# A change to a kernel

A Trainium2 kernel in Tile for eight cores. Each change is traced through the code before it is run; then its result is given, and at the end why.

## The inputs

From the reference program:

~~~python
kernel_name = 'mk_conv_attn_hybrid_d2_conv_nchw256_r2_8e67aa'
~~~

The reference program's inputs, by name, type and shape, before any split over the cores:

~~~text
x: bfloat16 [2, 128, 32, 32]
L0_conv_gn_weight: bfloat16 [128]
L0_conv_gn_bias: bfloat16 [128]
L0_conv_qkv_weight: bfloat16 [384, 128]
L0_conv_out_weight: bfloat16 [128, 128]
L0_conv_out_bias: bfloat16 [128]
L1_attn_Wk: bfloat16 [128, 128]
L1_attn_bk: bfloat16 [128]
L1_attn_Wq: bfloat16 [128, 128]
L1_attn_bq: bfloat16 [128]
L1_attn_Wv: bfloat16 [128, 128]
L1_attn_bv: bfloat16 [128]
L1_attn_Wr: bfloat16 [128, 128]
L1_attn_br: bfloat16 [128]
L1_ffn_Wr: bfloat16 [128, 8]
L1_ffn_br: bfloat16 [8]
L1_ffn_ln_g: bfloat16 [8, 128]
L1_ffn_ln_b: bfloat16 [8, 128]
L1_ffn_W1: bfloat16 [8, 128, 512]
L1_ffn_b1: bfloat16 [8, 512]
L1_ffn_W2: bfloat16 [8, 512, 128]
L1_ffn_b2: bfloat16 [8, 128]
~~~

## The kernel

This version passes the check below.

~~~python
import math
import ml_dtypes
import numpy as np
import concourse.bass as bass
from concourse import mybir
AF = mybir.ActivationFunctionType
ALU = mybir.AluOpType
AX = mybir.AxisListType
BF = mybir.dt.bfloat16
F32 = mybir.dt.float32
I32 = mybir.dt.int32
RG = [list(range(8))]
EPS = 1e-5
SAFE = 1e30
HALF_BITS = int(np.float32(0.5).view(np.int32))
def input_shard_spec():
    return {}
def kernel(tc, ins, outs):
    nc = tc.nc
    out = outs[0]
    PE, ACT, DVE, POOL, SP = (mybir.EngineType.PE, mybir.EngineType.Activation, mybir.EngineType.DVE,
                              mybir.EngineType.Pool, mybir.EngineType.SP)
    eye = np.eye(128, dtype=np.float32)
    hmask = np.kron(np.eye(8), np.ones((16, 16))).astype(np.float32)
    one0 = np.zeros((128, 128), np.float32)
    one0[0, :] = 1.0
    cb = np.concatenate([eye, np.ones((128, 128), np.float32), one0, hmask], axis=1)
    cbf_d = nc.inline_tensor(cb.astype(ml_dtypes.bfloat16), name="cbf")
    gmask = np.kron(np.eye(16), np.full((8, 8), 1.0 / 8)).astype(np.float32)
    hm4 = np.kron(np.eye(4), np.ones((32, 1))).astype(np.float32)
    cfm = np.concatenate([gmask, hm4, hm4 / math.sqrt(128.0), np.full((128, 2), -0.5, np.float32), np.full((128, 1), EPS, np.float32),
                          np.full((128, 5), 1.0, np.float32)], axis=1)
    cf_d = nc.inline_tensor(cfm, name="cf32")
    esel = np.zeros((128, 2, 128), np.float32)
    for e in range(8):
        esel[32 * (e % 4) + e, e // 4, :] = 1.0 / 128
    esel_d = nc.inline_tensor(esel.reshape(128, 256).astype(ml_dtypes.bfloat16), name="esel")
    with (
        tc.sbuf_pool(name="const", bufs=1) as cp,
        tc.sbuf_pool(name="work", bufs=2) as wp,
        tc.psum_pool(name="psT", bufs=4) as psT,
        tc.psum_pool(name="psM", bufs=4) as psM,
        tc.manual_schedule(engines={PE, ACT, DVE, POOL}),
    ):
        def mm_tile(shape, dt=F32):
            return psM.tile(shape, dt, name="mm", tag="mm")
        def bank(shape):
            return psT.tile(shape, F32, name="t", tag="t")
        def nosync(a, b):
            tc.add_manual_dep(a.ins, b.ins.name,
                              mybir.DependencyInfo(mybir.DependencyClass.NoSync, mybir.DependencyReason.DATA),
                              reason="engine order")
        x_sb = [cp.tile([128, 1024], BF, name=f"x{b}") for b in range(2)]
        xv = ins["x"][:].rearrange("b c h w -> b c (h w)")
        cbf = cp.tile([128, 512], BF, name="cbf_sb")
        qkvw = cp.tile([128, 3, 128], BF, name="qkvw")
        rows = cp.tile([32, 128], BF, name="rows")
        rows2 = cp.tile([32, 128], BF, name="rows2")
        row0 = cp.tile([128, 2, 128], BF, name="row0")
        cf = cp.tile([128, 144], F32, name="cf_sb")
        wsm = cp.tile([128, 5, 128], BF, name="wsm")
        w1_sb = cp.tile([128, 8, 512], BF, name="w1_sb")
        w2_sb = cp.tile([128, 8, 512], BF, name="w2_sb")
        xo = cp.tile([128, 2, 128], BF, name="xo")
        esl = cp.tile([128, 2, 128], BF, name="esl")
        b1_sb = cp.tile([128, 512], BF, name="b1_sb")
        wr_sb = cp.tile([128, 8], BF, name="wr_sb")
        fbr = cp.tile([128, 8], BF, name="fbr")
        b2_sb = cp.tile([8, 128], BF, name="b2_sb")
        ez = [cp.tile([128, 4, 2, 48], BF, name=f"ez{b}") for b in range(2)]
        va = [cp.tile([128, 8, 17], BF, name=f"va{b}") for b in range(2)]
        identf = cp.tile([128, 128], F32, name="identf")
        wrf = cp.tile([128, 8], F32, name="wrf")
        V = [cp.tile([128, 8, 4, 33], BF, name=f"v{b}") for b in range(2)]
        ident, onesb, one0b = cbf[:, 0:128], cbf[:, 128:256], cbf[:, 256:384]
        hmask3 = cbf[:, 384:512].rearrange("p (h v) -> p h v", h=8)
        gmaskf, hm4f, hinv, mhalf, epst = cf[:, 0:128], cf[:, 128:132], cf[:, 132:136], cf[:, 136:138], cf[:, 138:139]
        onesf = cf[:, 139:140]
        nc.sync.dma_start(out=x_sb[0][:], in_=xv[0])
        nc.scalar.dma_start(out=cbf[:, 0:128], in_=cbf_d[:, 0:128])
        nc.scalar.dma_start(out=qkvw[:], in_=ins["L0_conv_qkv_weight"][:].rearrange("(t p) c -> p t c", p=128))
        nc.scalar.preload_act_table_set("natural_log_exp_and_others")
        zz = cp.tile([128, 640], BF, name="zz")
        nc.vector.memset(zz[:], 0.0)
        def spin(n):
            w = bank([128, 512])
            for _ in range(n):
                nc.tensor.matmul(w[:], lhsT=zz[:, 0:128], rhs=zz[:, 128:640], start=True, stop=True)
        nc.vector.memset(rows[:], 0.0)
        nc.vector.memset(rows2[:], 0.0)
        nc.vector.memset(row0[:], 0.0)
        nc.sync.dma_start(out=cf[:], in_=cf_d[:])
        for i, n in enumerate(["L0_conv_gn_weight", "L0_conv_gn_bias"]):
            nc.sync.dma_start(out=rows[i : i + 1, :], in_=ins[n][:].unsqueeze(0))
        nc.sync.dma_start(out=x_sb[1][:], in_=xv[1])
        nc.sync.dma_start(out=cbf[:, 128:512], in_=cbf_d[:, 128:512])
        for i, n in enumerate(["L0_conv_out_weight", "L1_attn_Wk", "L1_attn_Wq", "L1_attn_Wv", "L1_attn_Wr"]):
            nc.sync.dma_start(out=wsm[:, i, :], in_=ins[n][:])
        nc.sync.dma_start(out=rows2[8:16, :], in_=ins["L1_ffn_ln_g"][:])
        nc.sync.dma_start(out=rows2[16:24, :], in_=ins["L1_ffn_ln_b"][:])
        nc.sync.dma_start(out=wr_sb[:], in_=ins["L1_ffn_Wr"][:])
        nc.sync.dma_start(out=fbr[:], in_=ins["L1_ffn_br"][:].unsqueeze(0).broadcast_to([128, 8]))
        nc.sync.dma_start(out=b2_sb[:], in_=ins["L1_ffn_b2"][:])
        nc.sync.dma_start(out=esl[:].rearrange("p e t -> p (e t)"), in_=esel_d[:])
        for g in range(4):
            nc.sync.dma_start(out=b1_sb[32 * g : 32 * g + 8, :], in_=ins["L1_ffn_b1"][:])
        for hf in range(2):
            nc.sync.dma_start(out=w1_sb[:, 4 * hf : 4 * hf + 4, :],
                              in_=ins["L1_ffn_W1"][4 * hf : 4 * hf + 4].rearrange("e d h -> d e h"))
        for hf in range(2):
            nc.sync.dma_start(out=w2_sb[:, 4 * hf : 4 * hf + 4, :].rearrange("p e (hc d) -> p e hc d", hc=4),
                              in_=ins["L1_ffn_W2"][4 * hf : 4 * hf + 4].rearrange("e (p hc) d -> p e hc d", hc=4))
        pid = nc.gpsimd.partition_id()
        for i, n in enumerate(["L1_attn_br", "L1_attn_bv"]):
            nc.gpsimd.dma_start(out=rows2[i : i + 1, :], in_=ins[n][:].unsqueeze(0))
        nc.gpsimd.dma_start(out=row0[0:1, 0, :], in_=ins["L0_conv_out_bias"][:].unsqueeze(0))
        nc.gpsimd.dma_start(out=row0[0:1, 1, :], in_=ins["L1_attn_bq"][:].unsqueeze(0))
        for b in range(2):
            nc.gpsimd.tensor_copy(
                out=xo[:, b, :].unsqueeze(2),
                in_=x_sb[b][:].rearrange("p (d j) -> p d j", j=8)[:, :, bass.ds(pid, 1)])
        for b in range(2):
            nc.gpsimd.memset(V[b][:, :, :, 32:33], 1.0)
            nc.gpsimd.memset(ez[b][:], 0.0)
            nc.gpsimd.memset(va[b][:, :, 16:17], 1.0)
        nc.gpsimd.tensor_copy(out=identf[:], in_=ident)
        etile = cp.tile([128, 8], F32, name="etile")
        nc.gpsimd.memset(etile[:], math.e)
        def pool_late():
            nc.gpsimd.tensor_copy(out=wrf[:], in_=wr_sb[:])
        wqkvT = cp.tile([128, 3, 128], BF, name="wqkvT")
        cols = cp.tile([128, 32], F32, name="cols")
        gbb = cp.tile([128, 1], BF, name="gbb")
        beta = cp.tile([128, 2], F32, name="beta")
        def s_w1():
            pt = mm_tile([128, 3, 128], BF)
            for t in range(3):
                nc.tensor.transpose(pt[:, t, :], qkvw[:, t, :], ident)
            nc.scalar.activation(
                out=wqkvT[:].rearrange("c t (n i) -> c n t i", n=4),
                in_=pt[:].rearrange("c t p -> c (t p)").rearrange("c (n t i) -> c n t i", n=4, t=3),
                func=AF.Copy)
            yield
            pt = mm_tile([128, 32], BF)
            nc.tensor.transpose(pt[:], rows[:], ident[0:32, 0:32])
            nc.vector.tensor_copy(out=cols[:], in_=pt[:])
            nc.vector.tensor_copy(out=gbb[:], in_=cols[:, 1:2])
            yield
            pt = mm_tile([128, 2])
            nc.tensor.matmul(pt[:, 0:1], lhsT=wqkvT[:, 0, :], rhs=gbb[:], start=True, stop=True)
            nc.tensor.matmul(pt[:, 1:2], lhsT=wqkvT[:, 2, :], rhs=gbb[:], start=True, stop=True)
            nc.vector.tensor_copy(out=beta[:, 0:2], in_=pt[:])
            yield
        K, Q, XN, PAY, ON, T1, PKQ, ALLP, QT, R2 = ([None, None] for _ in range(10))
        bad = cp.tile([128, 2], F32, name="bad")
        zr = [cp.tile([128, 4], F32, name=f"zr{b}") for b in range(2)]
        PT = [cp.tile([128, 8, 4, 128], BF, name=f"pT{b}") for b in range(2)]
        JUNK = cp.tile([128, 2, 1024], BF, name="junk")
        def s_gn(b):
            mv = wp.tile([128, 2], F32, name="gmv")
            gs = wp.tile([128, 5], F32, name="gs")
            nc.scalar.activation(out=JUNK[:, 0, :], in_=x_sb[b][:], func=AF.Square, accum_out=mv[:, 1:2])
            if b == 1:
                yield
            nc.vector.tensor_scalar(out=JUNK[:, 1, :], in0=x_sb[b][:], scalar1=1.0, scalar2=0.0, op0=ALU.mult, op1=ALU.add,
                                    accum_out=mv[:, 0:1])
            yield
            pg = mm_tile([128, 2])
            nc.tensor.matmul(pg[:], lhsT=gmaskf, rhs=mv[:], start=True, stop=True)
            yield
            nc.vector.tensor_scalar(out=gs[:, 0:2], in0=pg[:], scalar1=1.0 / 1024, scalar2=None, op0=ALU.mult)
            nc.vector.scalar_tensor_tensor(out=gs[:, 2:3], in0=gs[:, 0:1], scalar=gs[:, 0:1], in1=gs[:, 1:2],
                                           op0=ALU.mult, op1=ALU.subtract)
            xno = wp.tile([128, 128], BF, name="xno")
            xn = wp.tile([128, 1024], BF, name="xn")
            q = wp.tile([128, 4, 128], BF, name="q")
            k = wp.tile([128, 1024], BF, name="k")
            K[b], Q[b], XN[b] = k, q, xn
            parts = ((xno[:], xo[:, b, :], 0), (xn[:, 0:512], x_sb[b][:, 0:512], 1), (xn[:, 512:1024], x_sb[b][:, 512:1024], 1))
            if b == 0:
                nc.scalar.activation(out=gs[:, 3:4], in_=gs[:, 2:3], func=AF.Ln, scale=-1.0, bias=epst)
                nc.scalar.activation(out=gs[:, 3:4], in_=gs[:, 3:4], func=AF.Exp, scale=-0.5)
                yield
                nc.vector.tensor_mul(out=gs[:, 3:4], in0=gs[:, 3:4], in1=cols[:, 0:1])
                for o, i, w in parts:
                    nc.vector.tensor_scalar(out=o, in0=i, scalar1=gs[:, 0:1], scalar2=gs[:, 3:4], op0=ALU.subtract, op1=ALU.mult)
            else:
                nc.gpsimd.tensor_scalar(out=gs[:, 3:4], in0=gs[:, 2:3], scalar1=-1.0, scalar2=EPS, op0=ALU.mult, op1=ALU.add)
                nc.gpsimd.tensor_tensor(out=gs[:, 3:4], in0=gs[:, 3:4], in1=mhalf[:, 0:1], op=ALU.pow)
                nc.gpsimd.tensor_tensor(out=gs[:, 3:4], in0=gs[:, 3:4], in1=cols[:, 0:1], op=ALU.mult)
                nc.gpsimd.tensor_scalar(out=gs[:, 4:5], in0=gs[:, 0:1], scalar1=gs[:, 3:4], scalar2=-1.0, op0=ALU.mult, op1=ALU.mult)
                nc.gpsimd.tensor_scalar(out=parts[1][0], in0=parts[1][1], scalar1=gs[:, 3:4], scalar2=gs[:, 4:5], op0=ALU.mult, op1=ALU.add)
                yield
                for o, i, w in (parts[0], parts[2]):
                    nc.vector.tensor_scalar(out=o, in0=i, scalar1=gs[:, 3:4], scalar2=gs[:, 4:5], op0=ALU.mult, op1=ALU.add)
                yield
            ps = []
            for o, i, w in parts[:2]:
                p = mm_tile([128, 512 if w else 128])
                nc.tensor.matmul(p[:], lhsT=wqkvT[:, w, :], rhs=o, start=True, stop=True)
                ps.append(p)
            if b == 0:
                nc.scalar.activation(out=k[:, 0:512], in_=ps[1][:], func=AF.Copy)
            nc.vector.scalar_tensor_tensor(out=q[:], in0=ps[0][:].unsqueeze(1).broadcast_to([128, 4, 128]), scalar=beta[:, 0:1],
                                           in1=hinv.unsqueeze(2).broadcast_to([128, 4, 128]), op0=ALU.add, op1=ALU.mult)
            if b == 1:
                nc.vector.tensor_copy(out=k[:, 0:512], in_=ps[1][:])
            yield
            p = mm_tile([128, 512])
            nc.tensor.matmul(p[:], lhsT=wqkvT[:, 1, :], rhs=xn[:, 512:1024], start=True, stop=True)
            yield
            if b == 0:
                nc.scalar.activation(out=k[:, 512:1024], in_=p[:], func=AF.Copy)
            else:
                nc.vector.tensor_copy(out=k[:, 512:1024], in_=p[:])
            yield
        def s_v(b):
            xn, v = XN[b], V[b]
            for i in range(2):
                pv = mm_tile([128, 4, 128])
                for t in range(4):
                    kt = 4 * i + t
                    nc.tensor.matmul(pv[:, t, :], lhsT=xn[:, 128 * kt : 128 * kt + 128], rhs=wqkvT[:, 2, :],
                                     start=True, stop=True)
                nc.vector.tensor_copy(out=v[:, 4 * i : 4 * i + 4, :, 0:32], in_=pv[:].rearrange("p t (h d) -> p t h d", h=4))
                yield
        def s_t(b):
            k, q = K[b], Q[b]
            for kt in range(8):
                t = bank([128, 4, 128])
                nc.tensor.matmul(t[:], lhsT=k[:, 128 * kt : 128 * kt + 128], rhs=q[:], start=True, stop=True)
                nc.scalar.activation(out=PT[b][:, kt, :, :], in_=t[:], func=AF.Exp)
                yield
        def pv_mm(po, pt_sb, v, kts):
            for kt in kts:
                for h in range(4):
                    nc.tensor.matmul(po[:, h, :], lhsT=pt_sb[:, kt, h, :], rhs=v[:, kt, h, :],
                                     start=(kt == 0 and h == 0), stop=(kt == 7 and h == 3))
        def normalise(po, on, check=None):
            rc = wp.tile([128, 4], F32, name="rc")
            nc.vector.reciprocal(rc[:].unsqueeze(2), po[:, :, 32:33])
            nc.vector.tensor_tensor(out=on[:], in0=po[:, :, 0:32], in1=rc[:].unsqueeze(2).broadcast_to([128, 4, 32]), op=ALU.mult)
            if check is not None:
                nc.vector.tensor_tensor(out=check[:].unsqueeze(2), in0=po[:, :, 32:33], in1=rc[:].unsqueeze(2), op=ALU.max)
        def s_pv(b):
            po = mm_tile([128, 4, 33])
            for i in range(2):
                pv_mm(po, PT[b], V[b], range(4 * i, 4 * i + 4))
                yield
            on = wp.tile([128, 4, 32], BF, name="on")
            normalise(po, on, zr[b])
            ON[b] = on
            yield
        def attn_safe(b, on, sx):
            k, v, q = K[b], V[b], Q[b]
            mpad = wp.tile([128, 4, 32], F32, name="mpad", bufs=1)
            nc.vector.memset(mpad[:], 0.0)
            mh = wp.tile([128, 4, 2], F32, name="mh", bufs=1)
            for h in range(4):
                for i in range(2):
                    nc.tensor.matmul(sx[:], lhsT=q[32 * h : 32 * h + 32, h, :], rhs=k[32 * h : 32 * h + 32, 512 * i : 512 * i + 512],
                                     start=True, stop=True)
                    nc.vector.tensor_reduce(out=mh[:, h, i : i + 1], in_=sx[:], axis=AX.X, op=ALU.max, negate=True)
            nc.vector.tensor_tensor(out=mpad[:, :, 0:1], in0=mh[:, :, 0:1], in1=mh[:, :, 1:2], op=ALU.min)
            nc.tensor.transpose(sx[:, 0:128], mpad[:].rearrange("p h i -> p (h i)"), identf[:])
            mT = wp.tile([128, 128], BF, name="mT", bufs=1)
            nc.vector.tensor_copy(out=mT[:], in_=sx[:, 0:128])
            pt_sb = wp.tile([128, 8, 4, 128], BF, name="pT2", bufs=1)
            t = sx[:].rearrange("p (j q) -> p j q", j=4)
            for h in range(4):
                for i in range(2):
                    nc.tensor.matmul(t, lhsT=onesb[32 * h : 32 * h + 1, :],
                                     rhs=mT[32 * h : 32 * h + 1, :].unsqueeze(1).broadcast_to([1, 4, 128]),
                                     start=True, stop=False)
                    for j in range(4):
                        kt = 4 * i + j
                        nc.tensor.matmul(t[:, j, :], lhsT=k[32 * h : 32 * h + 32, 128 * kt : 128 * kt + 128],
                                         rhs=q[32 * h : 32 * h + 32, h, :], start=False, stop=(j == 3))
                    nc.scalar.activation(out=pt_sb[:, 4 * i : 4 * i + 4, h, :], in_=t, func=AF.Exp)
            po = sx[:, 0:132].rearrange("p (h d) -> p h d", h=4)
            pv_mm(po, pt_sb, v, range(8))
            normalise(po, on)
        wsmT = cp.tile([128, 5, 128], BF, name="wsmT")
        cols2 = cp.tile([128, 32], F32, name="cols2")
        bvb = cp.tile([128, 1], BF, name="bvb")
        dconst = cp.tile([128, 1], F32, name="dconst")
        gd = cp.tile([128, 8], F32, name="gd")
        M = cp.tile([128, 8, 128], BF, name="M")
        wt = cp.tile([128, 8, 512], BF, name="wt")
        woT, wkT, wrT = wsmT[:, 0, :], wsmT[:, 1, :], wsmT[:, 4, :]
        wkqvT = wsmT[:, 1:4, :]
        def s_w2():
            pt = mm_tile([128, 5, 128], BF)
            for t in range(5):
                nc.tensor.transpose(pt[:, t, :], wsm[:, t, :], ident)
            nc.vector.tensor_copy(out=wsmT[:], in_=pt[:])
            yield
            pt = mm_tile([128, 32], BF)
            nc.tensor.transpose(pt[:], rows2[:], ident[0:32, 0:32])
            nc.vector.tensor_copy(out=cols2[:], in_=pt[:])
            nc.vector.tensor_copy(out=bvb[:], in_=cols2[:, 1:2])
            nc.gpsimd.tensor_tensor(out=gd[:], in0=cols2[:, 16:24], in1=cols2[:, 8:16], op=ALU.subtract)
            nc.gpsimd.tensor_scalar(out=gd[:], in0=gd[:], scalar1=1.0 / 128, scalar2=1.0, op0=ALU.mult, op1=ALU.mult)
            for e in range(8):
                nc.gpsimd.tensor_scalar(out=M[:, e, :], in0=ident, scalar1=cols2[:, 8 + e : 9 + e], scalar2=gd[:, e : e + 1],
                                        op0=ALU.mult, op1=ALU.add)
            yield
            pt = mm_tile([128, 1])
            nc.tensor.matmul(pt[:], lhsT=wrT, rhs=bvb[:], start=True, stop=True)
            nc.vector.tensor_add(out=dconst[:], in0=pt[:], in1=cols2[:, 0:1])
            yield
        def s_wf():
            for r in range(2):
                pw = [bank([128, 512]) for _ in range(4)]
                for g in range(4):
                    nc.tensor.matmul(pw[g][:], lhsT=esl[32 * g : 32 * g + 8, r, :], rhs=b1_sb[32 * g : 32 * g + 8, :],
                                     start=True, stop=False)
                yield
                for g in range(4):
                    e = 4 * r + g
                    nc.tensor.matmul(pw[g][:], lhsT=M[:, e, :], rhs=w1_sb[:, e, :], start=False, stop=True)
                    nc.scalar.activation(out=wt[:, e, :], in_=pw[g][:], func=AF.Copy)
                    yield
        def s_chain(b, safe=False):
            pot = mm_tile([128, 128], BF)
            nc.tensor.transpose(pot[:], ON[b][:].rearrange("p h d -> p (h d)"), ident)
            p1 = mm_tile([128, 128])
            nc.tensor.matmul(p1[:], lhsT=xo[:, b, :], rhs=ident, start=True, stop=False)
            nc.tensor.matmul(p1[:], lhsT=one0b, rhs=row0[:, 0, :], start=False, stop=False)
            oT = wp.tile([128, 128], BF, name="oT")
            nc.vector.tensor_scalar(out=oT[:], in0=pot[:], scalar1=beta[:, 1:2], scalar2=None, op0=ALU.add)
            yield
            nc.tensor.matmul(p1[:], lhsT=oT[:], rhs=woT, start=False, stop=True)
            st = wp.tile([128, 6], F32, name="st1")
            nc.vector.bn_stats(st[:], p1[:])
            mv = wp.tile([128, 2], F32, name="mv1")
            nc.vector.bn_aggr(mv[:], st[:])
            rs = wp.tile([128, 1], F32, name="rs1")
            t1 = wp.tile([128, 128], F32, name="t1")
            T1[b] = t1
            if b == 1:
                nc.scalar.activation(out=rs[:], in_=mv[:, 1:2], func=AF.Ln, bias=epst)
                nc.scalar.activation(out=rs[:], in_=rs[:], func=AF.Exp, scale=-0.5)
            else:
                nc.vector.tensor_scalar(out=rs[:], in0=mv[:, 1:2], scalar1=EPS, scalar2=None, op0=ALU.add)
                nc.gpsimd.tensor_tensor(out=rs[:], in0=rs[:], in1=mhalf[:, 0:1], op=ALU.pow)
                nc.vector.tensor_scalar(out=t1[:], in0=p1[:], scalar1=dconst[:, 0:1], scalar2=None, op0=ALU.add)
            yield
            tn = wp.tile([128, 128], BF, name="tn")
            nc.vector.tensor_scalar(out=tn[:], in0=p1[:], scalar1=mv[:, 0:1], scalar2=rs[:, 0:1], op0=ALU.subtract, op1=ALU.mult)
            if b == 1:
                nc.scalar.activation(out=t1[:], in_=p1[:], func=AF.Identity, bias=dconst[:, 0:1])
            yield
            pkT = mm_tile([128, 128])
            pkq = mm_tile([128, 3, 128])
            nc.tensor.matmul(pkq[:], lhsT=tn[:], rhs=wkqvT, start=True, stop=False)
            nc.tensor.matmul(pkq[:, 1, :], lhsT=one0b, rhs=row0[:, 1, :], start=False, stop=not safe)
            PKQ[b] = pkq
            pay = wp.tile([128, 18], F32, name="pay")
            if safe:
                pkT = mm_tile([128, 128])
                nc.tensor.matmul(pkT[:], lhsT=wkT, rhs=tn[:], start=True, stop=True)
                nm = wp.tile([128, 1], BF, name="nm")
                nc.vector.tensor_reduce(out=nm[:], in_=pkT[:], axis=AX.X, op=ALU.max, negate=True)
                dg = wp.tile([128, 128], BF, name="dg")
                nc.vector.tensor_scalar(out=dg[:], in0=ident, scalar1=nm[:, 0:1], scalar2=None, op0=ALU.mult)
                nc.tensor.matmul(pkq[:, 0, :], lhsT=onesb, rhs=dg[:], start=False, stop=True)
                nc.vector.tensor_copy(out=pay[:, 17:18], in_=nm[:])
            nc.vector.tensor_copy(out=va[b][:, :, 0:16], in_=pkq[:, 2, :].rearrange("p (h v) -> p h v", h=8))
            if not safe:
                nc.vector.tensor_reduce(out=pay[:, 17:18], in_=zr[b][:], axis=AX.X, op=ALU.max)
            yield
            nc.scalar.activation(out=ez[b][:, :, :, 0:16],
                                 in_=pkq[:, 0, :].rearrange("p (q s i) -> p q s i", q=4, s=2), func=AF.Exp)
            ezf = ez[b][:].rearrange("p q s i -> p (q s i)")
            pc = mm_tile([128, 17])
            for s in range(2):
                for qd in range(4):
                    nc.tensor.matmul(pc[32 * qd : 32 * qd + 32, :], lhsT=ezf[:, 96 * qd + 32 * s : 96 * qd + 32 * s + 32],
                                     rhs=va[b][:, 2 * qd + s, :], start=(s == 0), stop=(s == 1))
            nc.vector.tensor_copy(out=pay[:, 0:17], in_=pc[:])
            ALLP[b] = xchg(pay)
            yield
        def xchg(pay):
            allp = wp.tile([128, 8, 18], F32, name="allp")
            with tc.collective(replica_groups=RG, shared_outs=[allp[:]], sems=1) as cc:
                (recv,) = cc.sems
                cc.remote_dma_broadcast_einops(allp[:], pay[:], remote_sem=recv, repeat="R p f -> S p R f")
                cc.wait_inc(recv, 16, acquire=[allp[:]])
            return allp
        def s_q(b):
            pkq = PKQ[b]
            qm = wp.tile([128, 8], F32, name="qm")
            q3 = pkq[:, 1, :].rearrange("p (h c) -> p h c", h=8)
            nc.vector.tensor_reduce(out=qm[:].unsqueeze(2), in_=q3, axis=AX.X, op=ALU.max)
            qe = wp.tile([128, 8, 16], F32, name="qe")
            nc.vector.tensor_tensor(out=qe[:], in0=q3, in1=qm[:].unsqueeze(2).broadcast_to([128, 8, 16]), op=ALU.subtract)
            nc.scalar.activation(out=qe[:], in_=qe[:], func=AF.Exp)
            yield
            qs = wp.tile([128, 8], F32, name="qs")
            nc.vector.tensor_reduce(out=qs[:].unsqueeze(2), in_=qe[:], axis=AX.X, op=ALU.add)
            nc.vector.reciprocal(qs[:], qs[:])
            qn = wp.tile([128, 8, 16], BF, name="qn")
            nc.vector.tensor_tensor(out=qn[:], in0=qe[:], in1=qs[:].unsqueeze(2).broadcast_to([128, 8, 16]), op=ALU.mult)
            yield
            pqt = mm_tile([128, 128], BF)
            nc.tensor.transpose(pqt[:], qn[:].rearrange("p h c -> p (h c)"), ident)
            qT = wp.tile([128, 128], BF, name="qT")
            nc.vector.tensor_copy(out=qT[:], in_=pqt[:])
            QT[b] = qT
            yield
        def s_b(b, safe=False):
            allp, qT, t1 = ALLP[b], QT[b], T1[b]
            cs = wp.tile([128, 18], F32, name="cs")
            if safe:
                nM = wp.tile([128, 1], F32, name="nM")
                nc.vector.tensor_reduce(out=nM[:], in_=allp[:, :, 17], axis=AX.X, op=ALU.min)
                w = wp.tile([128, 8], F32, name="w")
                nc.vector.tensor_scalar(out=w[:], in0=allp[:, :, 17], scalar1=-1.0, scalar2=nM[:, 0:1], op0=ALU.mult, op1=ALU.add)
                nc.scalar.activation(out=w[:], in_=w[:], func=AF.Exp)
                cw = wp.tile([128, 8, 17], F32, name="cw")
                nc.vector.tensor_tensor(out=cw[:], in0=allp[:, :, 0:17], in1=w[:].unsqueeze(2).broadcast_to([128, 8, 17]), op=ALU.mult)
                nc.vector.tensor_reduce(out=cs[:, 0:17].unsqueeze(2), in_=cw[:].rearrange("p s v -> p v s"), axis=AX.X, op=ALU.add)
            else:
                nc.vector.tensor_reduce(out=cs[:].unsqueeze(2), in_=allp[:].rearrange("p s v -> p v s"), axis=AX.X, op=ALU.add)
            rz = wp.tile([128, 1], F32, name="rz")
            nc.vector.reciprocal(rz[:], cs[:, 16:17])
            cblk = wp.tile([128, 8, 16], BF, name="cblk")
            nc.vector.scalar_tensor_tensor(out=cblk[:], in0=cs[:, 0:16].unsqueeze(1).broadcast_to([128, 8, 16]), scalar=rz[:, 0:1],
                                           in1=hmask3, op0=ALU.mult, op1=ALU.mult)
            if not safe:
                nc.gpsimd.tensor_tensor(out=bad[:, b : b + 1], in0=cs[:, 16:17], in1=rz[:], op=ALU.add)
                nc.gpsimd.tensor_tensor(out=bad[:, b : b + 1], in0=bad[:, b : b + 1], in1=cs[:, 17:18], op=ALU.add)
            yield
            pa = mm_tile([128, 128])
            nc.tensor.matmul(pa[:], lhsT=cblk[:].rearrange("p h v -> p (h v)"), rhs=qT[:], start=True, stop=True)
            a_sb = wp.tile([128, 128], BF, name="a_sb")
            nc.vector.tensor_copy(out=a_sb[:], in_=pa[:])
            yield
            po2 = mm_tile([128, 128])
            nc.tensor.matmul(po2[:], lhsT=wrT, rhs=a_sb[:], start=True, stop=True)
            t2 = wp.tile([128, 128], F32, name="t2")
            nc.vector.tensor_add(out=t2[:], in0=po2[:], in1=t1[:])
            st = wp.tile([128, 6], F32, name="st2")
            nc.vector.bn_stats(st[:], t2[:])
            mv = wp.tile([128, 2], F32, name="mv2")
            nc.vector.bn_aggr(mv[:], st[:])
            ve = wp.tile([128, 2], F32, name="ve2")
            nc.vector.tensor_scalar(out=ve[:, 0:1], in0=mv[:, 1:2], scalar1=1.0 + EPS, scalar2=EPS * EPS, op0=ALU.mult, op1=ALU.add)
            nc.vector.tensor_scalar(out=ve[:, 1:2], in0=mv[:, 1:2], scalar1=1.0, scalar2=EPS, op0=ALU.mult, op1=ALU.add)
            sc = wp.tile([128, 2], F32, name="sc2")
            if b == 0:
                nc.scalar.activation(out=sc[:], in_=ve[:], func=AF.Ln)
                nc.scalar.activation(out=sc[:], in_=sc[:], func=AF.Exp, scale=-0.5)
            else:
                nc.gpsimd.tensor_tensor(out=sc[:, 0:1], in0=ve[:, 0:1], in1=mhalf[:, 0:1], op=ALU.pow)
                nc.gpsimd.tensor_tensor(out=sc[:, 1:2], in0=ve[:, 1:2], in1=mhalf[:, 0:1], op=ALU.pow)
            yield
            xf = wp.tile([128, 128], BF, name="xf")
            nc.vector.tensor_scalar(out=xf[:], in0=t2[:], scalar1=mv[:, 0:1], scalar2=sc[:, 0:1], op0=ALU.subtract, op1=ALU.mult)
            pxt = mm_tile([128, 128], BF)
            nc.tensor.transpose(pxt[:], xf[:], ident)
            u = wp.tile([128, 128], F32, name="u")
            nc.vector.tensor_scalar(out=u[:], in0=t2[:], scalar1=mv[:, 0:1], scalar2=sc[:, 1:2], op0=ALU.subtract, op1=ALU.mult)
            xT = wp.tile([128, 128], BF, name="xT")
            nc.vector.tensor_scalar(out=xT[:], in0=pxt[:], scalar1=1.0, scalar2=None, op0=ALU.add)
            R2[b] = [t2, u, xT, None, None]
            yield
        def s_r(b):
            t2, u = R2[b][:2]
            put = mm_tile([128, 128])
            nc.tensor.transpose(put[:], u[:], identf[:])
            uT = wp.tile([128, 128], F32, name="uT")
            nc.vector.tensor_copy(out=uT[:], in_=put[:])
            yield
            pl = mm_tile([128, 8])
            nc.tensor.matmul(pl[:], lhsT=uT[:], rhs=wrf[:], start=True, stop=True)
            L = wp.tile([128, 8], F32, name="L")
            nc.vector.tensor_add(out=L[:], in0=pl[:], in1=fbr[:])
            top = wp.tile([128, 8], F32, name="top")
            nc.vector.max(top[:], L[:])
            nb = wp.tile([128, 1], F32, name="nb")
            nc.vector.tensor_scalar(out=nb[:], in0=top[:, 0:1], scalar1=top[:, 1:2], scalar2=-0.5, op0=ALU.add, op1=ALU.mult)
            mk = wp.tile([128, 8], F32, name="mk")
            nc.vector.tensor_scalar(out=mk[:], in0=L[:], scalar1=top[:, 1:2], scalar2=0.5, op0=ALU.is_ge, op1=ALU.mult)
            th = wp.tile([128, 8], F32, name="th")
            nc.scalar.activation(out=th[:], in_=L[:], func=AF.Tanh, bias=nb[:, 0:1])
            yield
            g = wp.tile([128, 8], F32, name="g")
            nc.vector.scalar_tensor_tensor(out=g[:], in0=th[:], scalar=1.0, in1=mk[:], op0=ALU.add, op1=ALU.mult)
            R2[b][3] = g
            pgt = mm_tile([8, 128])
            nc.tensor.transpose(pgt[:], g[:], identf[:])
            gT = wp.tile([8, 128], BF, name="gT")
            nc.vector.tensor_copy(out=gT[:], in_=pgt[:])
            yield
            pb = mm_tile([128, 128])
            nc.tensor.matmul(pb[:], lhsT=gT[:], rhs=b2_sb[:], start=True, stop=True)
            acc = wp.tile([128, 128], F32, name="acc")
            nc.vector.tensor_add(out=acc[:], in0=pb[:], in1=t2[:])
            R2[b][4] = acc
            yield
        HB = {}
        def s_up(b):
            xT = R2[b][2]
            for e in range(8):
                ph = bank([128, 4, 128])
                for hc in range(4):
                    nc.tensor.matmul(ph[:, hc, :], lhsT=wt[:, e, :].rearrange("c (p hc) -> c hc p", hc=4)[:, hc, :], rhs=xT[:],
                                     start=True, stop=True)
                hb = wp.tile([128, 4, 128], BF, name="hb", bufs=6)
                nc.scalar.activation(out=hb[:], in_=ph[:], func=AF.Gelu)
                HB[b, e] = hb
                yield
        OB = [None, None]
        def s_dn(b):
            for e in range(8):
                g, acc = R2[b][3:5]
                py = mm_tile([128, 128])
                for hc in range(4):
                    nc.tensor.matmul(py[:], lhsT=HB[b, e][:, hc, :], rhs=w2_sb[:, e, 128 * hc : 128 * hc + 128],
                                     start=(hc == 0), stop=(hc == 3))
                if e < 7:
                    nc.vector.scalar_tensor_tensor(out=acc[:], in0=py[:], scalar=g[:, e : e + 1], in1=acc[:], op0=ALU.mult, op1=ALU.add)
                else:
                    ob = wp.tile([128, 128], BF, name="ob")
                    nc.vector.scalar_tensor_tensor(out=ob[:], in0=py[:], scalar=g[:, e : e + 1], in1=acc[:], op0=ALU.mult, op1=ALU.add)
                    OB[b] = ob
                yield
        def s_out(b):
            pf = mm_tile([128, 128], BF)
            nc.tensor.transpose(pf[:], OB[b][:], ident)
            fin = wp.tile([128, 128], BF, name="fin")
            nc.vector.tensor_copy(out=fin[:], in_=pf[:])
            allx = wp.tile([128, 8, 128], BF, name="allx")
            with tc.collective(replica_groups=RG, shared_outs=[allx[:]], sems=1) as cc:
                (recv,) = cc.sems
                cc.remote_dma_broadcast_einops(allx[:], fin[:], remote_sem=recv, repeat="R p f -> S p R f")
                cc.wait_inc(recv, 16, acquire=[allx[:]])
            yield
            fo = wp.tile([128, 128, 8], BF, name="fo")
            od = out[b].rearrange("c h w -> c (h w)")
            for i in range(2):
                o, a = fo[:, 64 * i : 64 * i + 64, :].rearrange("p d j -> p j d"), allx[:, :, 64 * i : 64 * i + 64]
                if i == 0 or b == 0:
                    nc.vector.tensor_copy(out=o, in_=a)
                else:
                    nc.scalar.activation(out=o, in_=a, func=AF.Copy)
                nc.sync.dma_start(out=od[:, 512 * i : 512 * i + 512], in_=fo[:, 64 * i : 64 * i + 64, :].rearrange("p d j -> p (d j)"))
            yield
        def s_flag():
            pf = mm_tile([1, 2])
            nc.tensor.matmul(pf[:], lhsT=onesf, rhs=bad[:], start=True, stop=True)
            fs = cp.tile([1, 2], F32, name="fs")
            nc.vector.tensor_copy(out=fs[:], in_=pf[:])
            fl = cp.tile([1, 1], F32, name="fl")
            nc.vector.tensor_scalar(out=fl[:], in0=fs[:, 0:1], scalar1=fs[:, 1:2], scalar2=SAFE, op0=ALU.add, op1=ALU.is_le)
            FLAG.append(fl)
            yield
            FLAG.append(nc.values_load(FLAG[0][:].bitcast(I32)))
            yield
        FLAG = []
        def s_safe():
            with tc.If(FLAG[1] < HALF_BITS):
                for b in range(2):
                    on = wp.tile([128, 4, 32], BF, name="on")
                    sx = mm_tile([128, 512])
                    attn_safe(b, on, sx)
                    ON[b] = on
                    for stage in (s_chain(b, True), s_q(b), s_b(b, True), s_r(b)):
                        for _ in stage:
                            pass
                    up, dn = s_up(b), s_dn(b)
                    for _ in range(8):
                        next(up), next(dn)
                    for _ in s_out(b):
                        pass
            yield
        live = {}
        def go(*names):
            for n in names:
                n, _, c = n.partition("*")
                if n not in live:
                    f, a = n.rstrip("01"), n[len(n.rstrip("01")):]
                    live[n] = globals_[f](int(a)) if a else globals_[f]()
                for _ in range(int(c or 1)):
                    next(live[n], None)
        globals_ = dict(gn=s_gn, w=s_w1, v=s_v, fl=s_flag, safe=s_safe, t=s_t, pv=s_pv, ww=s_w2, wf=s_wf, ch=s_chain, q=s_q, b=s_b,
                        r=s_r, up=s_up, dn=s_dn, out=s_out)
        spin(8)
        go("gn0", "w", "w", "gn0", "gn0", "w")
        spin(5)
        go("gn1", "gn1", "gn0", "gn1", "gn0*2", "t0*4", "gn1", "gn1", "t0", "v0", "gn1", "t0*2", "gn1", "v0", "t0", "gn1", "pv0", "t1*3")
        go("pv0", "ww", "t1", "pv0", "ww", "ww", "ch0", "t1", "v1", "ch0", "t1", "v1", "t1*2", "ch0", "pv1", "ch0")
        pool_late()
        go("pv1", "ch0", "pv1", "ch1", "q0", "ch1", "wf", "q0", "ch1", "wf", "q0", "ch1", "ch1", "wf", "q1", "wf", "b0", "q1", "wf", "b0", "wf", "q1", "wf")
        go("b0", "wf*3", "b0", "r0")
        nc.scalar.preload_act_table_set("gelu_and_others")
        go("b1", "up0", "r0", "up0", "b1", "r0", "up0", "r0", "dn0", "b1", "up0", "dn0", "b1", "up0", "dn0", "fl", "up0", "dn0")
        go("up0", "dn0", "fl", "r1", "up0", "dn0", "r1", "up1", "dn0", "r1", "up1", "dn0", "r1", "up1")
        go("dn1", "up1", "out0", "dn1", "up1", "dn1", "up1", "dn1", "up1", "dn1", "up1", "dn1", "dn1", "dn1", "out1", "out0", "out1", "safe")
        assert all(next(g, None) is None for g in live.values())
~~~

## The check

Each version is built for the chip and then run in the instruction-level simulator with its race detector on. The run must end, and the outputs must be finite and agree with the reference within bounds. A version can fail by a data race, a semaphore race, a deadlock, NaN or inf, wrong values, a read of memory that it has not written, or a refusal by the build. The simulator fills memory that was never written with NaN and refuses most reads of bytes that still belong to an earlier tile. Tile gives a tile its slot at its first write; tiles of one tag take their slots in the order in which the code first writes them, while other ready work may be reordered; a deadlock over slots is found when the kernel is built.

## Change 1, to the kernel above

~~~diff
--- before.py
+++ after.py
@@ -53,7 +53,7 @@
         x_sb = [cp.tile([128, 1024], BF, name=f"x{b}") for b in range(2)]
         xv = ins["x"][:].rearrange("b c h w -> b c (h w)")
         cbf = cp.tile([128, 512], BF, name="cbf_sb")
-        qkvw = cp.tile([128, 3, 128], BF, name="qkvw")
+        qkvw = cp.tile([32, 4, 3, 128], BF, name="qkvw")
         rows = cp.tile([32, 128], BF, name="rows")
         rows2 = cp.tile([32, 128], BF, name="rows2")
         row0 = cp.tile([128, 2, 128], BF, name="row0")
@@ -78,7 +78,7 @@
         onesf = cf[:, 139:140]
         nc.sync.dma_start(out=x_sb[0][:], in_=xv[0])
         nc.scalar.dma_start(out=cbf[:, 0:128], in_=cbf_d[:, 0:128])
-        nc.scalar.dma_start(out=qkvw[:], in_=ins["L0_conv_qkv_weight"][:].rearrange("(t p) c -> p t c", p=128))
+        nc.scalar.dma_start(out=qkvw[:], in_=ins["L0_conv_qkv_weight"][:].rearrange("(n t d) c -> d n t c", n=4, t=3))
         nc.scalar.preload_act_table_set("natural_log_exp_and_others")
         zz = cp.tile([128, 640], BF, name="zz")
         nc.vector.memset(zz[:], 0.0)
@@ -128,37 +128,40 @@
         nc.gpsimd.memset(etile[:], math.e)
         def pool_late():
             nc.gpsimd.tensor_copy(out=wrf[:], in_=wr_sb[:])
-        wqkvT = cp.tile([128, 3, 128], BF, name="wqkvT")
+        G = cp.tile([128, 4, 128], BF, name="G")
+        wvT = cp.tile([128, 128], BF, name="wvT")
         cols = cp.tile([128, 32], F32, name="cols")
         gbb = cp.tile([128, 1], BF, name="gbb")
-        beta = cp.tile([128, 2], F32, name="beta")
+        beta = cp.tile([128, 1], F32, name="beta")
+        INV = 1.0 / math.sqrt(128.0)
         def s_w1():
-            pt = mm_tile([128, 3, 128], BF)
-            for t in range(3):
-                nc.tensor.transpose(pt[:, t, :], qkvw[:, t, :], ident)
-            nc.scalar.activation(
-                out=wqkvT[:].rearrange("c t (n i) -> c n t i", n=4),
-                in_=pt[:].rearrange("c t p -> c (t p)").rearrange("c (n t i) -> c n t i", n=4, t=3),
-                func=AF.Copy)
+            pgm = mm_tile([128, 4, 128])
+            for h in range(4):
+                nc.tensor.matmul(pgm[:, h, :], lhsT=qkvw[:, h, 0, :], rhs=qkvw[:, h, 1, :], start=True, stop=True)
+            pt = mm_tile([128, 4, 32], BF)
+            for h in range(4):
+                nc.tensor.transpose(pt[:, h, :], qkvw[:, h, 2, :], ident[0:32, 0:32])
+            nc.scalar.activation(out=wvT[:], in_=pt[:].rearrange("c h d -> c (h d)"), func=AF.Copy)
             yield
             pt = mm_tile([128, 32], BF)
             nc.tensor.transpose(pt[:], rows[:], ident[0:32, 0:32])
             nc.vector.tensor_copy(out=cols[:], in_=pt[:])
-            nc.vector.tensor_copy(out=gbb[:], in_=cols[:, 1:2])
-            yield
-            pt = mm_tile([128, 2])
-            nc.tensor.matmul(pt[:, 0:1], lhsT=wqkvT[:, 0, :], rhs=gbb[:], start=True, stop=True)
-            nc.tensor.matmul(pt[:, 1:2], lhsT=wqkvT[:, 2, :], rhs=gbb[:], start=True, stop=True)
-            nc.vector.tensor_copy(out=beta[:, 0:2], in_=pt[:])
-            yield
-        K, Q, XN, PAY, ON, T1, PKQ, ALLP, QT, R2 = ([None, None] for _ in range(10))
+            yield
+            nc.vector.tensor_scalar(out=G[:], in0=pgm[:], scalar1=INV, scalar2=None, op0=ALU.mult)
+            nc.gpsimd.tensor_copy(out=gbb[:], in_=cols[:, 1:2])
+            yield
+            pt = mm_tile([128, 1])
+            nc.tensor.matmul(pt[:], lhsT=wvT[:], rhs=gbb[:], start=True, stop=True)
+            nc.vector.tensor_copy(out=beta[:], in_=pt[:])
+            yield
+        QK, XN, ON, T1, PKQ, ALLP, QT, R2 = ([None, None] for _ in range(8))
         bad = cp.tile([128, 2], F32, name="bad")
         zr = [cp.tile([128, 4], F32, name=f"zr{b}") for b in range(2)]
         PT = [cp.tile([128, 8, 4, 128], BF, name=f"pT{b}") for b in range(2)]
         JUNK = cp.tile([128, 2, 1024], BF, name="junk")
         def s_gn(b):
             mv = wp.tile([128, 2], F32, name="gmv")
-            gs = wp.tile([128, 5], F32, name="gs")
+            gs = wp.tile([128, 6], F32, name="gs")
             nc.scalar.activation(out=JUNK[:, 0, :], in_=x_sb[b][:], func=AF.Square, accum_out=mv[:, 1:2])
             if b == 1:
                 yield
@@ -173,46 +176,41 @@
                                            op0=ALU.mult, op1=ALU.subtract)
             xno = wp.tile([128, 128], BF, name="xno")
             xn = wp.tile([128, 1024], BF, name="xn")
-            q = wp.tile([128, 4, 128], BF, name="q")
-            k = wp.tile([128, 1024], BF, name="k")
-            K[b], Q[b], XN[b] = k, q, xn
-            parts = ((xno[:], xo[:, b, :], 0), (xn[:, 0:512], x_sb[b][:, 0:512], 1), (xn[:, 512:1024], x_sb[b][:, 512:1024], 1))
+            qk = wp.tile([128, 4, 128], BF, name="qk")
+            QK[b], XN[b] = qk, xn
+            half = [(xn[:, 512 * i : 512 * i + 512], x_sb[b][:, 512 * i : 512 * i + 512]) for i in range(2)]
             if b == 0:
                 nc.scalar.activation(out=gs[:, 3:4], in_=gs[:, 2:3], func=AF.Ln, scale=-1.0, bias=epst)
                 nc.scalar.activation(out=gs[:, 3:4], in_=gs[:, 3:4], func=AF.Exp, scale=-0.5)
                 yield
-                nc.vector.tensor_mul(out=gs[:, 3:4], in0=gs[:, 3:4], in1=cols[:, 0:1])
-                for o, i, w in parts:
-                    nc.vector.tensor_scalar(out=o, in0=i, scalar1=gs[:, 0:1], scalar2=gs[:, 3:4], op0=ALU.subtract, op1=ALU.mult)
+                nc.vector.tensor_scalar(out=gs[:, 3:4], in0=gs[:, 3:4], scalar1=cols[:, 0:1], scalar2=None, op0=ALU.mult)
+                nc.vector.scalar_tensor_tensor(out=gs[:, 4:5], in0=gs[:, 0:1], scalar=gs[:, 3:4], in1=cols[:, 1:2],
+                                               op0=ALU.mult, op1=ALU.subtract)
+                nc.vector.tensor_scalar(out=xno[:], in0=xo[:, b, :], scalar1=gs[:, 3:4], scalar2=gs[:, 4:5], op0=ALU.mult, op1=ALU.subtract)
+                nc.vector.tensor_scalar(out=half[0][0], in0=half[0][1], scalar1=gs[:, 0:1], scalar2=gs[:, 3:4],
+                                        op0=ALU.subtract, op1=ALU.mult)
             else:
                 nc.gpsimd.tensor_scalar(out=gs[:, 3:4], in0=gs[:, 2:3], scalar1=-1.0, scalar2=EPS, op0=ALU.mult, op1=ALU.add)
                 nc.gpsimd.tensor_tensor(out=gs[:, 3:4], in0=gs[:, 3:4], in1=mhalf[:, 0:1], op=ALU.pow)
                 nc.gpsimd.tensor_tensor(out=gs[:, 3:4], in0=gs[:, 3:4], in1=cols[:, 0:1], op=ALU.mult)
                 nc.gpsimd.tensor_scalar(out=gs[:, 4:5], in0=gs[:, 0:1], scalar1=gs[:, 3:4], scalar2=-1.0, op0=ALU.mult, op1=ALU.mult)
-                nc.gpsimd.tensor_scalar(out=parts[1][0], in0=parts[1][1], scalar1=gs[:, 3:4], scalar2=gs[:, 4:5], op0=ALU.mult, op1=ALU.add)
-                yield
-                for o, i, w in (parts[0], parts[2]):
-                    nc.vector.tensor_scalar(out=o, in0=i, scalar1=gs[:, 3:4], scalar2=gs[:, 4:5], op0=ALU.mult, op1=ALU.add)
-                yield
-            ps = []
-            for o, i, w in parts[:2]:
-                p = mm_tile([128, 512 if w else 128])
-                nc.tensor.matmul(p[:], lhsT=wqkvT[:, w, :], rhs=o, start=True, stop=True)
-                ps.append(p)
+                nc.gpsimd.tensor_tensor(out=gs[:, 5:6], in0=gs[:, 4:5], in1=cols[:, 1:2], op=ALU.add)
+                nc.gpsimd.tensor_scalar(out=half[0][0], in0=half[0][1], scalar1=gs[:, 3:4], scalar2=gs[:, 4:5], op0=ALU.mult, op1=ALU.add)
+                yield
+                nc.vector.tensor_scalar(out=xno[:], in0=xo[:, b, :], scalar1=gs[:, 3:4], scalar2=gs[:, 5:6], op0=ALU.mult, op1=ALU.add)
+                nc.vector.tensor_scalar(out=half[1][0], in0=half[1][1], scalar1=gs[:, 3:4], scalar2=gs[:, 4:5], op0=ALU.mult, op1=ALU.add)
+            yield
+            p = mm_tile([128, 4, 128])
+            for h in range(4):
+                nc.tensor.matmul(p[:, h, :], lhsT=G[:, h, :], rhs=xno[:], start=True, stop=True)
             if b == 0:
-                nc.scalar.activation(out=k[:, 0:512], in_=ps[1][:], func=AF.Copy)
-            nc.vector.scalar_tensor_tensor(out=q[:], in0=ps[0][:].unsqueeze(1).broadcast_to([128, 4, 128]), scalar=beta[:, 0:1],
-                                           in1=hinv.unsqueeze(2).broadcast_to([128, 4, 128]), op0=ALU.add, op1=ALU.mult)
-            if b == 1:
-                nc.vector.tensor_copy(out=k[:, 0:512], in_=ps[1][:])
-            yield
-            p = mm_tile([128, 512])
-            nc.tensor.matmul(p[:], lhsT=wqkvT[:, 1, :], rhs=xn[:, 512:1024], start=True, stop=True)
-            yield
-            if b == 0:
-                nc.scalar.activation(out=k[:, 512:1024], in_=p[:], func=AF.Copy)
+                nc.scalar.activation(out=qk[:, 0:2, :], in_=p[:, 0:2, :], func=AF.Copy)
+                nc.vector.tensor_copy(out=qk[:, 2:4, :], in_=p[:, 2:4, :])
+                yield
+                nc.vector.tensor_scalar(out=half[1][0], in0=half[1][1], scalar1=gs[:, 0:1], scalar2=gs[:, 3:4],
+                                        op0=ALU.subtract, op1=ALU.mult)
             else:
-                nc.vector.tensor_copy(out=k[:, 512:1024], in_=p[:])
+                nc.vector.tensor_copy(out=qk[:], in_=p[:])
             yield
         def s_v(b):
             xn, v = XN[b], V[b]
@@ -220,15 +218,15 @@
                 pv = mm_tile([128, 4, 128])
                 for t in range(4):
                     kt = 4 * i + t
-                    nc.tensor.matmul(pv[:, t, :], lhsT=xn[:, 128 * kt : 128 * kt + 128], rhs=wqkvT[:, 2, :],
+                    nc.tensor.matmul(pv[:, t, :], lhsT=xn[:, 128 * kt : 128 * kt + 128], rhs=wvT[:],
                                      start=True, stop=True)
                 nc.vector.tensor_copy(out=v[:, 4 * i : 4 * i + 4, :, 0:32], in_=pv[:].rearrange("p t (h d) -> p t h d", h=4))
                 yield
         def s_t(b):
-            k, q = K[b], Q[b]
+            xn, qk = XN[b], QK[b]
             for kt in range(8):
                 t = bank([128, 4, 128])
-                nc.tensor.matmul(t[:], lhsT=k[:, 128 * kt : 128 * kt + 128], rhs=q[:], start=True, stop=True)
+                nc.tensor.matmul(t[:], lhsT=xn[:, 128 * kt : 128 * kt + 128], rhs=qk[:], start=True, stop=True)
                 nc.scalar.activation(out=PT[b][:, kt, :, :], in_=t[:], func=AF.Exp)
                 yield
         def pv_mm(po, pt_sb, v, kts):
@@ -252,13 +250,13 @@
             ON[b] = on
             yield
         def attn_safe(b, on, sx):
-            k, v, q = K[b], V[b], Q[b]
+            xn, v, qk = XN[b], V[b], QK[b]
             mpad = wp.tile([128, 4, 32], F32, name="mpad", bufs=1)
             nc.vector.memset(mpad[:], 0.0)
             mh = wp.tile([128, 4, 2], F32, name="mh", bufs=1)
             for h in range(4):
                 for i in range(2):
-                    nc.tensor.matmul(sx[:], lhsT=q[32 * h : 32 * h + 32, h, :], rhs=k[32 * h : 32 * h + 32, 512 * i : 512 * i + 512],
+                    nc.tensor.matmul(sx[:], lhsT=qk[:, h, :], rhs=xn[:, 512 * i : 512 * i + 512],
                                      start=True, stop=True)
                     nc.vector.tensor_reduce(out=mh[:, h, i : i + 1], in_=sx[:], axis=AX.X, op=ALU.max, negate=True)
             nc.vector.tensor_tensor(out=mpad[:, :, 0:1], in0=mh[:, :, 0:1], in1=mh[:, :, 1:2], op=ALU.min)
@@ -274,8 +272,7 @@
                                      start=True, stop=False)
                     for j in range(4):
                         kt = 4 * i + j
-                        nc.tensor.matmul(t[:, j, :], lhsT=k[32 * h : 32 * h + 32, 128 * kt : 128 * kt + 128],
-                                         rhs=q[32 * h : 32 * h + 32, h, :], start=False, stop=(j == 3))
+                        nc.tensor.matmul(t[:, j, :], lhsT=xn[:, 128 * kt : 128 * kt + 128], rhs=qk[:, h, :], start=False, stop=(j == 3))
                     nc.scalar.activation(out=pt_sb[:, 4 * i : 4 * i + 4, h, :], in_=t, func=AF.Exp)
             po = sx[:, 0:132].rearrange("p (h d) -> p h d", h=4)
             pv_mm(po, pt_sb, v, range(8))
@@ -328,7 +325,7 @@
             nc.tensor.matmul(p1[:], lhsT=xo[:, b, :], rhs=ident, start=True, stop=False)
             nc.tensor.matmul(p1[:], lhsT=one0b, rhs=row0[:, 0, :], start=False, stop=False)
             oT = wp.tile([128, 128], BF, name="oT")
-            nc.vector.tensor_scalar(out=oT[:], in0=pot[:], scalar1=beta[:, 1:2], scalar2=None, op0=ALU.add)
+            nc.vector.tensor_scalar(out=oT[:], in0=pot[:], scalar1=beta[:, 0:1], scalar2=None, op0=ALU.add)
             yield
             nc.tensor.matmul(p1[:], lhsT=oT[:], rhs=woT, start=False, stop=True)
             st = wp.tile([128, 6], F32, name="st1")
@@ -449,12 +446,8 @@
             nc.vector.tensor_scalar(out=ve[:, 0:1], in0=mv[:, 1:2], scalar1=1.0 + EPS, scalar2=EPS * EPS, op0=ALU.mult, op1=ALU.add)
             nc.vector.tensor_scalar(out=ve[:, 1:2], in0=mv[:, 1:2], scalar1=1.0, scalar2=EPS, op0=ALU.mult, op1=ALU.add)
             sc = wp.tile([128, 2], F32, name="sc2")
-            if b == 0:
-                nc.scalar.activation(out=sc[:], in_=ve[:], func=AF.Ln)
-                nc.scalar.activation(out=sc[:], in_=sc[:], func=AF.Exp, scale=-0.5)
-            else:
-                nc.gpsimd.tensor_tensor(out=sc[:, 0:1], in0=ve[:, 0:1], in1=mhalf[:, 0:1], op=ALU.pow)
-                nc.gpsimd.tensor_tensor(out=sc[:, 1:2], in0=ve[:, 1:2], in1=mhalf[:, 0:1], op=ALU.pow)
+            nc.gpsimd.tensor_tensor(out=sc[:, 0:1], in0=ve[:, 0:1], in1=mhalf[:, 0:1], op=ALU.pow)
+            nc.gpsimd.tensor_tensor(out=sc[:, 1:2], in0=ve[:, 1:2], in1=mhalf[:, 0:1], op=ALU.pow)
             yield
             xf = wp.tile([128, 128], BF, name="xf")
             nc.vector.tensor_scalar(out=xf[:], in0=t2[:], scalar1=mv[:, 0:1], scalar2=sc[:, 0:1], op0=ALU.subtract, op1=ALU.mult)
@@ -587,16 +580,16 @@
                     next(live[n], None)
         globals_ = dict(gn=s_gn, w=s_w1, v=s_v, fl=s_flag, safe=s_safe, t=s_t, pv=s_pv, ww=s_w2, wf=s_wf, ch=s_chain, q=s_q, b=s_b,
                         r=s_r, up=s_up, dn=s_dn, out=s_out)
-        spin(8)
-        go("gn0", "w", "w", "gn0", "gn0", "w")
-        spin(5)
-        go("gn1", "gn1", "gn0", "gn1", "gn0*2", "t0*4", "gn1", "gn1", "t0", "v0", "gn1", "t0*2", "gn1", "v0", "t0", "gn1", "pv0", "t1*3")
-        go("pv0", "ww", "t1", "pv0", "ww", "ww", "ch0", "t1", "v1", "ch0", "t1", "v1", "t1*2", "ch0", "pv1", "ch0")
+        spin(7)
+        go("gn0", "w", "w", "gn0", "gn0", "w", "gn1", "gn0")
+        spin(3)
+        go("gn0", "t0*2", "gn1", "gn0", "t0*2", "gn1", "gn1", "v0", "t0", "w", "t0", "t0", "gn1", "v0", "gn1", "t0", "t1*2", "ww", "pv0", "t1")
+        go("ww", "t1", "pv0", "pv0", "t1", "v1", "ch0", "t1", "v1", "ch0", "t1", "ww", "ch0", "t1")
         pool_late()
-        go("pv1", "ch0", "pv1", "ch1", "q0", "ch1", "wf", "q0", "ch1", "wf", "q0", "ch1", "ch1", "wf", "q1", "wf", "b0", "q1", "wf", "b0", "wf", "q1", "wf")
-        go("b0", "wf*3", "b0", "r0")
+        go("pv1", "ch0", "pv1", "pv1", "ch1", "ch0", "ch1", "wf*2", "ch1", "q0", "ch1", "wf", "ch1", "q0", "wf", "q1", "q0", "b0")
         nc.scalar.preload_act_table_set("gelu_and_others")
-        go("b1", "up0", "r0", "up0", "b1", "r0", "up0", "r0", "dn0", "b1", "up0", "dn0", "b1", "up0", "dn0", "fl", "up0", "dn0")
-        go("up0", "dn0", "fl", "r1", "up0", "dn0", "r1", "up1", "dn0", "r1", "up1", "dn0", "r1", "up1")
-        go("dn1", "up1", "out0", "dn1", "up1", "dn1", "up1", "dn1", "up1", "dn1", "up1", "dn1", "dn1", "dn1", "out1", "out0", "out1", "safe")
+        go("wf", "b0", "wf", "q1", "b0", "wf", "q1", "wf", "b0", "wf", "wf")
+        go("r0", "up0", "b1", "r0", "up0", "b1", "r0", "up0", "b1", "r0", "up0", "dn0", "b1", "up0", "dn0", "r1", "up0", "dn0")
+        go("up0", "dn0", "r1", "up0", "dn0", "r1", "up1", "dn0", "r1", "up1", "dn0", "fl", "up1")
+        go("dn0", "dn1", "up1", "out0", "dn1", "up1", "dn1", "up1", "fl", "dn1", "up1", "dn1", "up1", "dn1", "dn1", "dn1", "out1", "out0", "out1", "safe")
         assert all(next(g, None) is None for g in live.values())
~~~

### Trace

1. Hunks in order.
   - `qkvw` becomes [32,4,3,128], and its load is rearranged as `(n t d) c -> d n t c`.
   - `wqkvT` is replaced by `G` [128,4,128] and `wvT` [128,128]. `beta` shrinks to one column, and `s_w1` is rewritten with four yields.
   - `gs` grows to 6 columns. `q` and `k` become `qk`, and `s_gn` gets new yields.
   - `s_v`, `s_t` and `attn_safe` use `wvT`, `xn` and `qk`. `s_chain` reads `beta[:, 0:1]`.
   - `s_b` always computes `pow` on Pool. The `go` sequences, spin counts and table preload position change.

2. Weight layout. The old copy out of PSUM split the 384 rows as n=4, t=3, i=32. The new load splits them as `(n t d)` with n=4, t=3, so d=32. Head h, type t, row d map to the same source rows. Per partition the tile is 4·3·128 bf16, and the partition count of 32 matches `d`.

3. Algebra of `G`. `matmul(pgm[:, h, :], lhsT=qkvw[:, h, 0, :], rhs=qkvw[:, h, 1, :])` contracts 32 rows and gives sum over d of Wq[d,c]·Wk[d,c']. Then `lhsT=G[:, h, :], rhs=xno[:]` sums over c and leaves c' on the partitions, so `qk` is Wk^T Wq xno for each head, scaled by `INV`. `s_t` contracts that with `xn` over 128 channels, which gives the old score. The query bias now has to sit in `xno`. For b=0, `gs[:, 4:5]` is mean·s − bias, and `xno` is x·s minus that. For b=1, `gs[:, 5:6]` adds the bias to −mean·s. Both agree with the old `beta[:, 0:1]` term.

4. PSUM flags. The four matmuls into `pgm`, and likewise into `p`, share one 2 KiB bank, and each has start=True. Does a later start damage an earlier head? The Trainium skill (PSUM page) states that the first-matmul flag clears bits and not data. No head accumulates afterwards, so the values stay.

5. Slots of tag `mm` (4). The early first writes are `pgm`, `pt`, `pt` (columns), then `pg` of gn0: four slots. `pgm` is read by `nc.vector.tensor_scalar(out=G[:], in0=pgm[:] ...)` in the third `w`, issued before gn0's `p` is allocated. The fifth tile can take the slot of `pgm` or of an evacuated `pt`, so no cycle arises there.

6. `s_gn` stages against the sequence. For b=0 the yields come after the statistics, after `pg`, after Exp, after `xno` with half 0, after `qk`, and after half 1: six. The calls are `gn0` three times, once before `spin(3)`, then two more: six. `t0*2` after the fifth call reads xn columns 0:256 and `qk`, both written. The sixth call precedes the next `t0*2` and the `t0` with kt=4, which is the first to read column 512. For b=1 there are six yields and 1+5 calls, and the last precedes `t1*2`.

7. `s_w1` has four yields. The fourth `w` stands in the second long `go`, before any `ch0`, so `beta` is written before `scalar1=beta[:, 0:1]`. `s_v` has two calls per batch, `s_t` eight (t0: 2+2+1+1+1+1; t1: 2+1+5), and `s_pv` three.

8. `s_w2` against `s_chain`. `s_w2` has three stages: `wsmT`, then `cols2`, `bvb` and `M`, then `nc.vector.tensor_add(out=dconst[:], in0=pt[:], in1=cols2[:, 0:1])`. In the old order "ww","ww","ww" all came before the first "ch0". In the new order the calls are:
   - "ww" number 1: near the end of the second long `go`.
   - "ww" number 2: first in the next `go`.
   - then "t1","pv0","pv0","t1","v1","ch0","t1","v1","ch0","t1","ww","ch0".

   Number 3 therefore falls after the second "ch0".

9. Does the second "ch0" read `dconst`? The first call ends at the yield after `oT`. The second runs `matmul(p1[:], lhsT=oT[:], rhs=woT ...)`, `bn_stats`, `bn_aggr`, and then, as b is 0, the else branch: `nc.vector.tensor_scalar(out=t1[:], in0=p1[:], scalar1=dconst[:, 0:1], ...)`. Only then comes the yield. So the read of `dconst` is issued before its only writer.

10. Could anything close that? `dconst = cp.tile([128, 1], F32, name="dconst")` has no memset, and no other line writes it. Could the scheduler move the writer ahead? Both instructions are on `nc.vector`, and DVE is in `manual_schedule(engines={PE, ACT, DVE, POOL})`. In trace order the access is a read followed by a write, so the dependency recorded is that the write must follow the read. The writer also needs its matmul on `wrT` and `bvb`, issued later on PE. No line reverses the order. The value read belongs to a tile without any write, and it flows into `t1[0]`, then `t2` and the output of batch 0.

11. The b=1 branch reads `dconst` in the third "ch1", after the third "ww", so only batch 0 is hit. `woT` in the same second "ch0" comes from "ww" number 1, and `wkqvT` in the fourth "ch0" also comes after it; those are in order.

12. Remaining counts. `wf` has ten yields and 2+1+1+6 calls. `ch0` has 3+2 and `ch1` five. `q0` and `q1` have three each, and "q0" number 3 precedes "b0". `b0` has 1+3 and `b1` four. `up0` has 6+2 and `dn0` 3+4+1. "fl" comes after the first "b1", so both columns of `bad` exist. The final assertion could not have caught misordering, since `next(g, None)` returns None in either case.

13. Pool operands. `pow` reads `ve` and `mhalf`, both in SBUF. `gbb` is copied from `cols` in SBUF, and `G` leaves PSUM through Vector. Nothing there breaks the rule that Pool cannot touch PSUM.

14. Weighing. The early read of `dconst` is certain on every run and independent of timing. The projection algebra, PSUM slots and other orderings hold. The forecast is a failure as a read of memory never written, met at the `t1` instruction of batch 0. If the read itself were let through, the NaN fill would carry on into the output, which is the second choice.

Verdict before the run: it reads memory that it has not written, or goes out of bounds (chance of passing: 3 in 100).

### Result

The version read memory that it had not written, or went out of bounds.

~~~text
concourse.bass_interp.WorkerFailure: Worker process crashed during simulation: 1 (exit code 1), 2 (exit code 1), 3 (exit code 1), 4 (exit code 1), 5 (exit code 1), 6 (exit code 1), 7 (exit code 1), 8 (exit code 1)
Worker 1 raised RuntimeError: Attempt to read data for sbuf tensor dconst_197 (id: 47) accessed memory that's uninitialized
(The other workers' errors are in this exception's `raised`, and on stderr.)
~~~

## Trying a fix

Steps 8 to 10 found this fault: dconst_197 in the message is the tile `dconst`, read by the second "ch0" before the third "ww" writes it. A repair can issue that "ww" before the second "ch0"; moving the one name keeps the rest of the new order.

~~~diff
--- before.py
+++ after.py
@@ -585,5 +585,5 @@
         spin(3)
         go("gn0", "t0*2", "gn1", "gn0", "t0*2", "gn1", "gn1", "v0", "t0", "w", "t0", "t0", "gn1", "v0", "gn1", "t0", "t1*2", "ww", "pv0", "t1")
-        go("ww", "t1", "pv0", "pv0", "t1", "v1", "ch0", "t1", "v1", "ch0", "t1", "ww", "ch0", "t1")
+        go("ww", "t1", "pv0", "pv0", "t1", "v1", "ch0", "t1", "v1", "ww", "ch0", "t1", "ch0", "t1")
         pool_late()
         go("pv1", "ch0", "pv1", "pv1", "ch1", "ch0", "ch1", "wf*2", "ch1", "q0", "ch1", "wf", "ch1", "q0", "wf", "q1", "q0", "b0")
~~~

The writer of `dconst` now precedes both readers, and its inputs `wrT`, `bvb` and `cols2` come from the first two "ww" calls. The second "ch0" allocates no `mm` tile, so the first-write order of that tag is unchanged and no slot cycle is added. All call counts stay. What remains is a fault that the crash hid, such as the bf16 rounding of `G` and `qk` or the later reordered stages; their printed order reads sound. Chance of passing: 88 in 100.

The patched version passed the check.

The run confirms that the order cures the fault for the simulator; the patched version was not run on a chip. Nothing of the change is given up except that the third "ww" now stands ahead of the second "ch0" in the manual order. Another place to mend was the b=0 read of `dconst`: put after the stage's yield, as for b=1, it would run in the third "ch0". The untaken safe path's new algebra, if the flag never chose it, stays unproven.

## Why change 1 failed

The deciding rule, that a tile must be written before it is read, comes from the message and the check; the order comes from the code. The original kernel had all three "ww" before the first "ch0", which protected the read. By inference a chip would go wrong too: whatever bytes SBUF held there would be added into `t1`, then `t2` and batch 0's output (not run).

The trace in hindsight. Steps 8 and 9 decided it, and step 10 confirmed that one line alone writes the tile; these three hold. Recounting the calls gives 6 for each of `gn0` and `gn1`, 8 for each of `t0` and `t1`, 10 for `wf` and 5 for each of `ch0` and `ch1`, as the trace has them. The patched version keeps the projection algebra, the PSUM flags and the slot use of steps 3 to 5; a deadlock over slots is found when the kernel is built, so that doubt is settled by the build, while those about the algebra and the flags are settled only for the simulator and for the path that it ran. No second fault showed.

To carry over. When a change reorders generator stages that run by name, list for each moved stage the tiles it writes and the tiles it reads, and check that each read is still issued after the write whose value it needs, branch by branch.
